# A change to a kernel

A Trainium2 kernel in Tile for eight cores. Each change is traced through the code before it is run; then its result is given, and at the end why.

## The inputs

From the reference program:

~~~python
kernel_name = 'mk_conv_attn_hybrid_d2_conv_nchw128_8ac8be'
~~~

The reference program's inputs, by name, type and shape, before any split over the cores:

~~~text
x: bfloat16 [4, 128, 64, 64]
L0_conv_mask: bfloat16 [4, 1, 256, 256]
L1_attn_W_qkv: bfloat16 [128, 384]
L1_attn_b_qkv: bfloat16 [384]
L1_attn_W_proj: bfloat16 [128, 128]
L1_attn_b_proj: bfloat16 [128]
L1_ffn_gate_w: bfloat16 [64, 128]
L1_ffn_gate_b: bfloat16 [64]
L1_ffn_weight1: bfloat16 [64, 129, 512]
L1_ffn_weight2: bfloat16 [64, 513, 128]
~~~

## The kernel

This version passes the check below.

~~~python
import math
import ml_dtypes
import numpy as np
import concourse.bass as bass
from concourse import mybir
from concourse.kernels.custom_comms.mesh import (
    tile_mesh_allgather_device,
    tile_mesh_alltoall_device,
)
F32 = mybir.dt.float32
BF = mybir.dt.bfloat16
I16 = mybir.dt.int16
AF = mybir.ActivationFunctionType
OP = mybir.AluOpType
AX = mybir.AxisListType
GROUPS = [list(range(8))]
LOG2E = 1.0 / math.log(2.0)
QSCALE = 128.0 * LOG2E / math.sqrt(128.0)
ESCALE = math.log(2.0) / 128.0
CENTER = math.log2(1.00085)
IBIAS = 128.0 * (127.0 - math.log2(3.0) - CENTER)
DVE_SLOTS = (2, 6, 10)
DVE_PERIOD = 11
LOOKAHEAD = 2
def input_shard_spec():
    return {
        "x": (("core_a", "core_b"), None, None, None),
        "L1_ffn_weight1": (("core_a", "core_b", "hbm"), None, None),
        "L1_ffn_weight2": (("core_a", "core_b", "hbm"), None, None),
    }
def _bf(a):
    return np.asarray(a, dtype=np.float32).astype(ml_dtypes.bfloat16)
def kernel(tc, ins, outs):
    nc = tc.nc
    out = outs[0]
    pid = nc.partition_id()
    half = pid % 2
    eye = nc.inline_tensor(_bf(np.eye(128)), name="c_eye")
    cen = np.eye(128, dtype=np.float32) - 1.0 / 128.0
    cenb_d = nc.inline_tensor(_bf(cen), name="c_cenb")
    cenf_d = nc.inline_tensor(cen.astype(np.float32), name="c_cenf")
    gm = np.kron(np.eye(32), np.full((4, 4), 0.25)).astype(np.float32)
    gmat_d = nc.inline_tensor(gm, name="c_gmat")
    tri = np.zeros((32, 32), np.float32)
    for a in range(32):
        for b in range(32):
            if abs(a - b) <= 1:
                tri[a, b] = 1.0
    tri_d = nc.inline_tensor(tri, name="c_tri")
    fl = np.ones((2, 18, 32), np.float32)
    fl[0, 0] = 0.0
    fl[1, 17] = 0.0
    flp = np.ones((2, 5 * 128), np.float32)
    flp[:, :576] = fl.reshape(2, 576)
    flag_d = nc.inline_tensor(
        np.ascontiguousarray(flp.reshape(2, 5, 128).transpose(0, 2, 1)), name="c_flag"
    )
    vm = np.ones((128, 3), np.float32)
    vm[0::32, 0] = 0.0
    vm[31::32, 1] = 0.0
    vm_d = nc.inline_tensor(vm, name="c_vm")
    with tc.sbuf_pool(name="keep", bufs=1) as kp, tc.sbuf_pool(
        name="work", bufs=2
    ) as wk, tc.psum_pool(name="ps", bufs=1) as pp:
        s0cm = tc.sbuf_pool(name="stage0", bufs=1)
        s0 = s0cm.__enter__()
        def sc(shape=(128, 1024), dt=F32):
            return pp.tile(list(shape), dt, tag="sc", bufs=3, name="sc")
        X = s0.tile([128, 64, 64], BF, name="X")
        xs = ins["x"][0]
        for q in range(4):
            eng = (nc.sync, nc.scalar)[q % 2]
            eng.dma_start(out=X[:, 16 * q : 16 * q + 16, :], in_=xs[:, 16 * q : 16 * q + 16, :])
        xm = s0.tile([128, 32, 64], BF, name="xm")
        nc.sync.dma_start(out=xm[:], in_=xs[:, bass.ds(half * 32, 32), :])
        flag = kp.tile([128, 5], F32, name="flag")
        nc.sync.dma_start(out=flag[:], in_=flag_d[bass.ds(half, 1), :, :].rearrange("a p k -> p (a k)"))
        vmask = kp.tile([128, 3], F32, name="vmask")
        nc.sync.dma_start(out=vmask[:], in_=vm_d[:, :])
        ident = kp.tile([128, 128], BF, name="ident")
        nc.sync.dma_start(out=ident[:], in_=eye[:, :])
        cenb = kp.tile([128, 128], BF, name="cenb")
        nc.sync.dma_start(out=cenb[:], in_=cenb_d[:, :])
        cenf = kp.tile([128, 128], F32, name="cenf")
        nc.sync.dma_start(out=cenf[:], in_=cenf_d[:, :])
        gmat = s0.tile([128, 128], F32, name="gmat")
        nc.scalar.dma_start(out=gmat[:], in_=gmat_d[:, :])
        tri_t = s0.tile([32, 32], F32, name="tri_t")
        nc.scalar.dma_start(out=tri_t[:], in_=tri_d[:, :])
        mrow = s0.tile([32, 256], BF, name="mrow")
        nc.scalar.dma_start(
            out=mrow[:], in_=ins["L0_conv_mask"][0, 0].rearrange("(i s) w -> i s w", s=8)[:, 0, :]
        )
        wqkv = kp.tile([128, 128, 3], BF, name="wqkv")
        nc.sync.dma_start(out=wqkv[:], in_=ins["L1_attn_W_qkv"][:, :].rearrange("e (n w) -> e n w", w=3))
        bqkv = kp.tile([128, 3], BF, name="bqkv")
        nc.sync.dma_start(out=bqkv[:], in_=ins["L1_attn_b_qkv"][:].rearrange("(p w) -> p w", w=3))
        wproj = kp.tile([128, 128], BF, name="wproj")
        nc.sync.dma_start(out=wproj[:], in_=ins["L1_attn_W_proj"][:, :])
        bproj = kp.tile([128, 1], BF, name="bproj")
        nc.sync.dma_start(out=bproj[:], in_=ins["L1_attn_b_proj"][:].rearrange("(p w) -> p w", w=1))
        gw = kp.tile([64, 128], BF, name="gw")
        nc.sync.dma_start(out=gw[:], in_=ins["L1_ffn_gate_w"][:, :])
        gb = kp.tile([64, 1], BF, name="gb")
        nc.sync.dma_start(out=gb[:], in_=ins["L1_ffn_gate_b"][:].rearrange("(p w) -> p w", w=1))
        b1r = kp.tile([8, 512], BF, name="b1r")
        b2r = kp.tile([8, 128], BF, name="b2r")
        W1, W2 = ins["L1_ffn_weight1"], ins["L1_ffn_weight2"]
        nc.scalar.dma_start(out=b1r[:], in_=W1[:, 128, :])
        nc.scalar.dma_start(out=b2r[:], in_=W2[:, 512, :])
        onesb = kp.tile([128, 128], BF, name="onesb")
        nc.vector.memset(onesb[:], 1.0)
        twosb = kp.tile([128, 32], BF, name="twosb")
        nc.vector.memset(twosb[:], 2.0)
        meanb = kp.tile([128, 128], BF, name="meanb")
        nc.vector.memset(meanb[:], 1.0 / 128.0)
        meanf = kp.tile([128, 128], F32, name="meanf")
        nc.vector.memset(meanf[:], 1.0 / 128.0)
        onesf = kp.tile([32, 128], F32, name="onesf")
        nc.vector.memset(onesf[:], 1.0)
        eps5 = kp.tile([128, 1], F32, name="eps5")
        nc.vector.memset(eps5[:], 1e-5)
        wq = kp.tile([128, 128], BF, name="wq")
        wkk = kp.tile([128, 128], BF, name="wkk")
        wv = kp.tile([128, 128], BF, name="wv")
        for w, t in enumerate((wq, wkk, wv)):
            nc.gpsimd.tensor_copy(out=t[:], in_=wqkv[:, :, w])
        bqk = kp.tile([128, 3], F32, name="bqk")
        nc.gpsimd.tensor_copy(out=bqk[:], in_=bqkv[:])
        nc.vector.tensor_scalar(
            out=bqk[:, 0:1], in0=bqkv[:, 0:1], scalar1=QSCALE, scalar2=None, op0=OP.mult
        )
        bpe = kp.tile([128, 1], F32, name="bpe")
        pt = sc()
        nc.tensor.matmul(pt[:, 0:1], lhsT=wproj[:], rhs=bqkv[:, 2:3], start=True, stop=True)
        nc.vector.tensor_tensor(out=bpe[:], in0=pt[:, 0:1], in1=bproj[:], op=OP.add)
        gwT = kp.tile([128, 64], F32, name="gwT")
        pt = sc((128, 2048), BF)
        nc.tensor.transpose(pt[:, 0:64], gw[:], ident[0:64, 0:64])
        for c in range(4):
            nc.tensor.transpose(pt[:, 64 + 8 * c : 72 + 8 * c], b1r[:, 128 * c : 128 * c + 128], ident[0:8, 0:8])
        nc.tensor.transpose(pt[:, 96:104], b2r[:], ident[0:8, 0:8])
        nc.vector.tensor_copy(out=gwT[:], in_=pt[:, 0:64])
        b1 = kp.tile([128, 4, 8], F32, name="b1")
        nc.vector.tensor_copy(out=b1[:].rearrange("p c e -> p (c e)"), in_=pt[:, 64:96])
        b2 = kp.tile([128, 8], F32, name="b2")
        nc.vector.tensor_copy(out=b2[:], in_=pt[:, 96:104])
        gbf = kp.tile([64, 1], F32, name="gbf")
        nc.vector.tensor_copy(out=gbf[:], in_=gb[:])
        mpad = s0.tile([32, 34], F32, name="mpad")
        nc.gpsimd.memset(mpad[:], 0.0)
        nc.gpsimd.tensor_copy(out=mpad[:, 1:33], in_=mrow[:].rearrange("p (j s) -> p j s", s=8)[:, :, 0])
        mj = s0.tile([32, 32], F32, name="mj")
        nc.gpsimd.tensor_tensor(out=mj[:], in0=mpad[:, 0:32], in1=mpad[:, 1:33], op=OP.add)
        nc.gpsimd.tensor_tensor(out=mj[:], in0=mj[:], in1=mpad[:, 2:34], op=OP.add)
        md = s0.tile([32, 32, 32], F32, name="md")
        nc.gpsimd.tensor_tensor(
            out=md[:],
            in0=tri_t[:].unsqueeze(2).broadcast_to((32, 32, 32)),
            in1=mj[:].unsqueeze(1).broadcast_to((32, 32, 32)),
            op=OP.mult,
        )
        pt = sc()
        mdf = md[:].rearrange("p (i r) j -> p r i j", r=8)
        for s in range(2):
            nc.tensor.matmul(pt[:, 512 * s : 512 * s + 512], lhsT=onesf[:], rhs=mdf[:, 4 * s : 4 * s + 4], start=True, stop=True)
        mm = s0.tile([128, 1024], BF, name="mm")
        nc.vector.tensor_scalar(out=mm[:], in0=pt[:], scalar1=0.0, scalar2=None, op0=OP.is_equal)
        st = s0.tile([128, 8, 6], F32, name="st")
        Xf = X[:].rearrange("p a b -> p (a b)")
        for q in range(8):
            nc.vector.bn_stats(out=st[:, q, :], in_=Xf[:, 512 * q : 512 * q + 512])
        mv = s0.tile([128, 4], F32, name="mv")
        nc.vector.bn_aggr(out=mv[:, 0:2], in_=st[:].rearrange("p a b -> p (a b)"))
        nc.vector.tensor_tensor(out=mv[:, 2:3], in0=mv[:, 0:1], in1=mv[:, 0:1], op=OP.mult)
        nc.vector.tensor_tensor(out=mv[:, 1:2], in0=mv[:, 1:2], in1=mv[:, 2:3], op=OP.add)
        pt = sc()
        nc.tensor.matmul(pt[:, 0:2], lhsT=gmat[:], rhs=mv[:, 0:2], start=True, stop=True)
        gs = s0.tile([128, 6], F32, name="gs")
        nc.vector.tensor_copy(out=gs[:, 0:2], in_=pt[:, 0:2])
        nc.vector.tensor_tensor(out=gs[:, 2:3], in0=gs[:, 0:1], in1=gs[:, 0:1], op=OP.mult)
        nc.vector.tensor_tensor(out=gs[:, 2:3], in0=gs[:, 1:2], in1=gs[:, 2:3], op=OP.subtract)
        nc.scalar.activation(gs[:, 3:4], gs[:, 2:3], AF.Ln, bias=eps5[:])
        nc.scalar.activation(gs[:, 4:5], gs[:, 3:4], AF.Exp, scale=-0.5)
        nc.vector.scalar_tensor_tensor(
            out=gs[:, 5:6], in0=gs[:, 0:1], scalar=-1.0, in1=gs[:, 4:5], op0=OP.mult, op1=OP.mult
        )
        rs, nb = gs[:, 4:5], gs[:, 5:6]
        Xs = [s0.tile([128, 36, 32], BF, name=f"Xs{v}") for v in range(3)]
        for v in range(3):
            nc.gpsimd.memset(Xs[v][:], 0.0)
        Xv = X[:].rearrange("p (i a) (j b) -> p i a j b", a=2, b=2)
        nc.vector.tensor_scalar(
            out=Xs[1][:, 2:34, :], in0=Xv[:, :, 0, :, 0], scalar1=rs, scalar2=nb, op0=OP.mult, op1=OP.add
        )
        nc.scalar.activation(Xs[0][:, 2:34, 1:32], Xv[:, :, 0, 0:31, 0], AF.Identity, scale=rs, bias=nb)
        nc.gpsimd.tensor_scalar(
            out=Xs[2][:, 2:34, 0:31], in0=Xv[:, :, 0, 1:32, 0], scalar1=rs, scalar2=nb, op0=OP.mult, op1=OP.add
        )
        XQ = s0.tile([128, 2, 2, 1026], BF, name="XQ")
        nc.gpsimd.memset(XQ[:, :, :, 0:1], 0.0)
        nc.gpsimd.memset(XQ[:, :, :, 1025:1026], 0.0)
        for a in range(2):
            for b in range(2):
                src = X[:].rearrange("p (i l a) (j b) -> p a b l i j", l=8, a=2, b=2)[:, a, b]
                dst = XQ[:, a, b, 1:1025].rearrange("p (l i j) -> p l i j", l=8, i=4)
                eng = nc.vector if b == 0 else nc.gpsimd
                eng.tensor_scalar(out=dst, in0=src, scalar1=rs, scalar2=nb, op0=OP.mult, op1=OP.add)
        Qs = [s0.tile([128, 20, 32], BF, name=f"Qs{v}") for v in range(3)]
        for v in range(3):
            nc.gpsimd.tensor_copy(out=Qs[v][:], in_=Xs[v][:, bass.ds(half * 16, 20), :])
        sq = [s0.tile([128, 36, 32], BF, name=f"sq{v}") for v in range(3)]
        for v in range(3):
            nc.scalar.activation(sq[v][:], Xs[v][:], AF.Square)
        def lwin(t, u, s):
            return t[:, 1 + u : 33 + u, :].rearrange("p (i r) j -> p r i j", r=8)[:, 4 * s : 4 * s + 4]
        pt = sc()
        for s in range(2):
            n = 0
            for u in range(3):
                for v in range(3):
                    nc.tensor.matmul(
                        pt[:, 512 * s : 512 * s + 512],
                        lhsT=onesb[:],
                        rhs=lwin(sq[v], u, s),
                        start=n == 0,
                        stop=n == 8,
                    )
                    n += 1
        rn = s0.tile([128, 1024], F32, name="rn")
        nc.vector.tensor_scalar(out=rn[:], in0=pt[:], scalar1=1e-8, scalar2=None, op0=OP.max)
        nc.scalar.activation(rn[:], rn[:], AF.Ln)
        nc.scalar.activation(rn[:], rn[:], AF.Exp, scale=-0.5)
        nc.vector.scalar_tensor_tensor(out=rn[:], in0=rn[:], scalar=10.0, in1=mm[:], op0=OP.mult, op1=OP.mult)
        YT = s0.tile([128, 10, 18, 34], BF, name="YT")
        nc.gpsimd.memset(YT[:, :, :, 0:1], 0.0)
        nc.gpsimd.memset(YT[:, :, :, 33:34], 0.0)
        em = [s0.tile([128, 10, 4, 32], BF, name=f"em{i}") for i in range(2)]
        for i in range(2):
            nc.gpsimd.memset(em[i][:, 0, 0, :], 0.0)
            nc.gpsimd.memset(em[i][:, 9, 3, :], 0.0)
        for k in range(5):
            nr = 4 if k < 4 else 2
            M = 32 * nr
            pt = sc()
            for s in range(2):
                n = 0
                for u in range(3):
                    for v in range(3):
                        nc.tensor.matmul(
                            pt[:M, 512 * s : 512 * s + 512],
                            lhsT=Qs[v][:, 4 * k + u : 4 * k + u + nr, :],
                            rhs=lwin(Xs[v], u, s),
                            start=n == 0,
                            stop=n == 8,
                        )
                        n += 1
            S = wk.tile([128, 1024], F32, name="S")
            mx = wk.tile([128, 4], F32, name="mx")
            nc.vector.tensor_tensor_reduce(
                out=S[:M], in0=pt[:M], in1=rn[:M], scale=1.0, scalar=-3.0e38,
                op0=OP.mult, op1=OP.max, accum_out=mx[:M, 0:1],
            )
            nc.vector.tensor_scalar(out=mx[:M, 1:2], in0=mx[:M, 0:1], scalar1=-1.0, scalar2=None, op0=OP.mult)
            ee = wk.tile([128, 1024], BF, name="ee")
            nc.scalar.activation(ee[:M], S[:M], AF.Exp, bias=mx[:M, 1:2], accum_out=mx[:M, 2:3])
            nc.vector.reciprocal(out=mx[:M, 3:4], in_=mx[:M, 2:3])
            nc.vector.tensor_tensor(out=mx[:M, 3:4], in0=mx[:M, 3:4], in1=flag[:M, k : k + 1], op=OP.mult)
            e = em[k % 2]
            nc.vector.scalar_tensor_tensor(
                out=e[:M, 1:9].rearrange("p r a b -> p (r a b)"), in0=ee[:M], scalar=mx[:M, 3:4], in1=mm[:M],
                op0=OP.mult, op1=OP.mult,
            )
            nc.gpsimd.tensor_copy(out=e[:M, 0, 1:4, :], in_=e[:M, 8, 0:3, :])
            nc.gpsimd.tensor_copy(out=e[:M, 9, 0:3, :], in_=e[:M, 1, 1:4, :])
            pt = sc((128, 16, 128), BF)
            for r in range(10):
                nc.tensor.transpose(pt[:, r, :M], e[:M, r].rearrange("p a b -> p (a b)"), ident[:M, :M])
            nc.vector.tensor_copy(
                out=YT[:, :, 4 * k : 4 * k + nr, 1:33],
                in_=pt[:, 0:10, :M].rearrange("p r (a b) -> p r a b", b=32),
            )
        XT = s0.tile([128, 2, 4, 8, 128], BF, name="XT")
        n = 0
        for a in range(2):
            for v, (b, off, mk) in enumerate(((1, 0, 0), (0, 1, 2), (1, 1, 2), (0, 2, 1))):
                pt = sc((128, 16, 128), BF)
                for lc in range(8):
                    o = 128 * lc + off
                    nc.tensor.transpose(pt[:, lc, :], XQ[:, a, b, o : o + 128], ident[:])
                if n % 2 == 0:
                    nc.scalar.activation(XT[:, a, v], pt[:, 0:8, :], AF.Copy, scale=vmask[:, mk : mk + 1])
                else:
                    nc.vector.tensor_scalar(
                        out=XT[:, a, v], in0=pt[:, 0:8, :], scalar1=vmask[:, mk : mk + 1], scalar2=None, op0=OP.mult
                    )
                n += 1
        R = [s0.tile([128, 8, 16, 34], BF, name=f"R{a}") for a in range(2)]
        nc.vector.tensor_tensor(out=R[0][:], in0=YT[:, 1:9, 1:17, :], in1=YT[:, 0:8, 0:16, :], op=OP.add)
        nc.vector.tensor_tensor(out=R[1][:], in0=YT[:, 1:9, 1:17, :], in1=YT[:, 2:10, 2:18, :], op=OP.add)
        T = kp.tile([128, 32, 64], F32, name="T")
        for a in range(2):
            pt = sc()
            for b in range(2):
                n = 0
                for v, off in (((1, 1), (3, 0)), ((0, 2), (2, 1)))[b]:
                    for lc in range(8):
                        nc.tensor.matmul(
                            pt[:, 512 * b : 512 * b + 512],
                            lhsT=XT[:, a, v, lc, :],
                            rhs=R[a][:, lc, :, off : off + 32],
                            start=n == 0,
                            stop=n == 15,
                        )
                        n += 1
                nc.vector.scalar_tensor_tensor(
                    out=T[:, a::2, b::2],
                    in0=pt[:, 512 * b : 512 * b + 512].rearrange("p (i j) -> p i j", j=32),
                    scalar=0.25,
                    in1=xm[:, a::2, b::2],
                    op0=OP.mult,
                    op1=OP.add,
                )
        Tf = T[:].rearrange("p a b -> p (a b)")
        z = kp.tile([128, 2048], BF, name="z")
        def layer_norm(src, cen_t, mean_t, z_out, mid):
            pt = sc()
            nc.tensor.matmul(pt[:, 0:512], lhsT=cen_t[:], rhs=src, start=True, stop=True)
            sqd = wk.tile([128, 512], mid, tag="sqd" + str(mid), name="sqd")
            nc.scalar.activation(sqd[:], pt[:, 0:512], AF.Square)
            nc.tensor.matmul(pt[:, 512:1024], lhsT=mean_t[:], rhs=sqd[:], start=True, stop=True)
            rstd = wk.tile([128, 512], F32, name="rstd")
            nc.scalar.activation(rstd[:], pt[:, 512:1024], AF.Ln, bias=eps5[:])
            nc.scalar.activation(rstd[:], rstd[:], AF.Exp, scale=-0.5)
            nc.vector.tensor_tensor(out=z_out, in0=pt[:, 0:512], in1=rstd[:], op=OP.mult)
        for c in range(4):
            tb = wk.tile([128, 512], BF, name="tb")
            nc.vector.tensor_copy(out=tb[:], in_=Tf[:, 512 * c : 512 * c + 512])
            layer_norm(tb[:], cenb, meanb, z[:, 512 * c : 512 * c + 512], BF)
        s0cm.__exit__(None, None, None)
        lpcm = tc.sbuf_pool(name="late", bufs=1, reuse_waits="tile")
        lp = lpcm.__enter__()
        w1 = lp.tile([128, 8, 512], BF, name="w1")
        w2 = lp.tile([128, 8, 4, 128], BF, name="w2")
        zall = lp.tile([128, 8, 2048], BF, name="zall")
        tile_mesh_allgather_device(tc, zall[:], z[:], "R p f -> S p R f", replica_groups=GROUPS)
        zp = lp.tile([128, 2048], BF, name="zp")
        other = (pid // 2) * 2 + 1 - half
        nc.sync.dma_start(out=zp[:], in_=zall[:, bass.ds(other, 1), :].rearrange("p a f -> p (a f)"))
        Q = lp.tile([128, 2048], BF, name="Q")
        K = lp.tile([128, 2, 2048], BF, name="K")
        V = lp.tile([128, 2, 16, 128], BF, name="V")
        V2 = lp.tile([128, 2, 16, 128], BF, name="V2")
        for c in range(2):
            pt = sc()
            for s in range(2):
                o = 1024 * c + 512 * s
                nc.tensor.matmul(pt[:, 512 * s : 512 * s + 512], lhsT=wq[:], rhs=z[:, o : o + 512], start=True, stop=True)
            nc.vector.tensor_scalar(
                out=Q[:, 1024 * c : 1024 * c + 1024], in0=pt[:], scalar1=QSCALE, scalar2=bqk[:, 0:1], op0=OP.mult, op1=OP.add
            )
        def make_kv(side, src):
            for c in range(2):
                pt = sc()
                for s in range(2):
                    o = 1024 * c + 512 * s
                    nc.tensor.matmul(pt[:, 512 * s : 512 * s + 512], lhsT=wkk[:], rhs=src[:, o : o + 512], start=True, stop=True)
                nc.scalar.activation(K[:, side, 1024 * c : 1024 * c + 1024], pt[:], AF.Identity, bias=bqk[:, 1:2])
            for c in range(2):
                pt = sc((128, 8, 128))
                for m in range(8):
                    o = 1024 * c + 128 * m
                    nc.tensor.matmul(pt[:, m, :], lhsT=src[:, o : o + 128], rhs=wv[:], start=True, stop=True)
                nc.vector.tensor_copy(out=V[:, side, 8 * c : 8 * c + 8, :], in_=pt[:])
                nc.vector.tensor_scalar(
                    out=V2[:, side, 8 * c : 8 * c + 8, :], in0=V[:, side, 8 * c : 8 * c + 8, :], scalar1=2.0, scalar2=None, op0=OP.mult
                )
        make_kv(0, z)
        make_kv(1, zp)
        for e in range(8):
            nc.sync.dma_start(out=w1[:, e, :], in_=W1[e, 0:128, :])
            nc.sync.dma_start(out=w2[:, e], in_=W2[e, 0:512, :].rearrange("(c p) o -> p c o", p=128))
        T2 = lp.tile([128, 2048], F32, name="T2")
        zT = lp.tile([128, 16, 128], BF, name="zT")
        LG = lp.tile([64, 2048], F32, name="LG")
        m8 = lp.tile([64, 4, 8], F32, name="m8")
        seq = [(qb, kc, hp) for qb in range(4) for kc in range(32) for hp in range(2)]
        acc = {}
        def scores(n):
            qb, kc, hp = seq[n]
            pt = sc((128, 2, 512))
            for j in range(2):
                h = 2 * hp + j
                nc.tensor.matmul(
                    pt[:, j, :],
                    lhsT=K[32 * h : 32 * h + 32, kc // 16, 128 * (kc % 16) : 128 * (kc % 16) + 128],
                    rhs=Q[32 * h : 32 * h + 32, 512 * qb : 512 * qb + 512],
                    start=True,
                    stop=True,
                )
            return pt
        def expo(n, pt):
            if n % DVE_PERIOD in DVE_SLOTS:
                ib = wk.tile([128, 2, 512], I16, bufs=3, name="ib")
                nc.vector.tensor_scalar(out=ib[:], in0=pt[:], scalar1=IBIAS, scalar2=0.0, op0=OP.add, op1=OP.max)
                eb = wk.tile([128, 2, 512], I16, bufs=3, name="eb")
                nc.vector.tensor_scalar(out=eb[:], in0=ib[:], scalar1=0x7F80, scalar2=None, op0=OP.bitwise_and)
                ub = wk.tile([128, 2, 512], I16, bufs=2, name="ub")
                nc.vector.tensor_scalar(
                    out=ub[:], in0=ib[:], scalar1=0x7F, scalar2=0x3F80, op0=OP.bitwise_and, op1=OP.bitwise_or
                )
                bu = wk.tile([128, 2, 512], BF, bufs=3, name="bu")
                nc.vector.tensor_tensor(out=bu[:], in0=ib[:].bitcast(BF), in1=ub[:].bitcast(BF), op=OP.mult)
                return ((eb[:].bitcast(BF), V2, twosb), (bu[:], V, onesb))
            at = wk.tile([128, 2, 512], BF, bufs=4, name="at")
            nc.scalar.activation(at[:], pt[:], AF.Exp, scale=ESCALE)
            return ((at[:], V, onesb),)
        def av(n, parts):
            qb, kc, hp = seq[n]
            if kc == 0 and hp == 0:
                acc["av"] = pp.tile([128, 512], F32, tag="av", name="av")
                acc["sm"] = pp.tile([128, 512], F32, tag="sm", name="sm")
            for i, (a, vv, on) in enumerate(parts):
                first = kc == 0 and i == 0
                last = kc == 31 and i == len(parts) - 1
                for j in range(2):
                    h = 2 * hp + j
                    nc.tensor.matmul(
                        acc["av"][32 * h : 32 * h + 32, :],
                        lhsT=vv[:, kc // 16, kc % 16, 32 * h : 32 * h + 32],
                        rhs=a[:, j, :],
                        start=first,
                        stop=last,
                    )
                for j in range(2):
                    h = 2 * hp + j
                    nc.tensor.matmul(
                        acc["sm"][32 * h : 32 * h + 32, :],
                        lhsT=on[:, 0:32],
                        rhs=a[:, j, :],
                        start=first,
                        stop=last,
                    )
        def block_end(qb):
            ri = wk.tile([128, 512], F32, name="ri")
            nc.scalar.activation(ri[:], acc["sm"][:], AF.Ln)
            nc.scalar.activation(ri[:], ri[:], AF.Exp, scale=-1.0)
            o = wk.tile([128, 512], BF, name="o")
            nc.vector.tensor_tensor(out=o[:], in0=acc["av"][:], in1=ri[:], op=OP.mult)
            pt = sc()
            nc.tensor.matmul(pt[:, 0:512], lhsT=wproj[:], rhs=o[:], start=True, stop=True)
            t2 = T2[:, 512 * qb : 512 * qb + 512]
            nc.vector.scalar_tensor_tensor(
                out=t2, in0=pt[:, 0:512], scalar=bpe[:], in1=Tf[:, 512 * qb : 512 * qb + 512], op0=OP.add, op1=OP.add
            )
            z2 = wk.tile([128, 512], F32, name="z2")
            layer_norm(t2, cenf, meanf, z2[:], F32)
            pt = sc()
            nc.tensor.matmul(pt[:64, 0:512], lhsT=gwT[:], rhs=z2[:], start=True, stop=True)
            lg = LG[:, 512 * qb : 512 * qb + 512]
            nc.vector.tensor_scalar(out=lg, in0=pt[:64, 0:512], scalar1=gbf[:], scalar2=None, op0=OP.add)
            nc.vector.max(out=m8[:, qb, :], in_=lg)
            z2b = wk.tile([128, 512], BF, name="z2b")
            nc.gpsimd.tensor_copy(out=z2b[:], in_=z2[:])
            pt = sc((128, 16, 128), BF)
            for m in range(4):
                nc.tensor.transpose(pt[:, m, :], z2b[:, 128 * m : 128 * m + 128], ident[:])
            nc.vector.tensor_copy(out=zT[:, 4 * qb : 4 * qb + 4, :], in_=pt[:, 0:4, :])
        pend = {}
        for n in range(len(seq) + LOOKAHEAD):
            if n < len(seq):
                pend[n] = expo(n, scores(n))
            m = n - LOOKAHEAD
            if m >= 0:
                av(m, pend.pop(m))
                if m % 64 == 63:
                    block_end(m // 64)
        pk = lp.tile([64, 12], F32, name="pk")
        nc.vector.memset(pk[:], 0.0)
        nc.vector.max(out=pk[:, 0:8], in_=m8[:].rearrange("p a b -> p (a b)"))
        nm = lp.tile([64, 8], F32, name="nm")
        nc.vector.tensor_scalar(out=nm[:, 0:1], in0=pk[:, 0:1], scalar1=-1.0, scalar2=None, op0=OP.mult)
        PE_ = lp.tile([64, 2048], BF, name="PE_")
        nc.scalar.activation(PE_[:], LG[:], AF.Exp, bias=nm[:, 0:1], accum_out=pk[:, 8:9])
        call = lp.tile([64, 8, 12], F32, name="call")
        tile_mesh_allgather_device(tc, call[:], pk[:], "R p f -> S p R f", replica_groups=GROUPS)
        cd = lp.tile([64, 2, 12], F32, name="cd")
        nc.vector.tensor_copy(out=cd[:], in_=call[:, bass.ds((pid // 2) * 2, 2), :])
        g8 = lp.tile([64, 8], F32, name="g8")
        nc.vector.max(out=g8[:], in_=cd[:, :, 0:8])
        nc.vector.tensor_scalar(out=nm[:, 1:2], in0=g8[:, 0:1], scalar1=-1.0, scalar2=None, op0=OP.mult)
        nc.scalar.activation(nm[:, 2:4], cd[:, :, 0], AF.Exp, bias=nm[:, 1:2])
        nc.scalar.activation(nm[:, 4:5], pk[:, 0:1], AF.Exp, bias=nm[:, 1:2])
        nc.vector.tensor_tensor(out=nm[:, 2:4], in0=nm[:, 2:4], in1=cd[:, :, 8], op=OP.mult)
        nc.vector.tensor_tensor(out=nm[:, 5:6], in0=nm[:, 2:3], in1=nm[:, 3:4], op=OP.add)
        nc.vector.reciprocal(out=nm[:, 6:7], in_=nm[:, 5:6])
        nc.vector.tensor_tensor(out=nm[:, 7:8], in0=nm[:, 6:7], in1=nm[:, 4:5], op=OP.mult)
        P = lp.tile([64, 2048], BF, name="P")
        nc.vector.scalar_tensor_tensor(
            out=P[:], in0=LG[:], scalar=g8[:, 7:8], in1=PE_[:], op0=OP.is_ge, op1=OP.mult
        )
        nc.vector.tensor_scalar(out=P[:], in0=P[:], scalar1=nm[:, 7:8], scalar2=None, op0=OP.mult)
        PT = lp.tile([128, 16, 64], BF, name="PT")
        pt = sc((128, 32, 64), BF)
        for m in range(16):
            nc.tensor.transpose(pt[:, m, :], P[:, 128 * m : 128 * m + 128], ident[0:64, 0:64])
        nc.vector.tensor_copy(out=PT[:], in_=pt[:, 0:16, :])
        pt = sc()
        for m in range(16):
            nc.tensor.matmul(pt[:, 0:64], lhsT=zT[:, m, :], rhs=PT[:, m, :], start=m == 0, stop=m == 15)
        ps_ = lp.tile([128, 8, 8], F32, name="ps_")
        nc.vector.tensor_copy(out=ps_[:].rearrange("p a b -> p (a b)"), in_=pt[:, 0:64])
        pr = lp.tile([128, 8, 8], F32, name="pr")
        tile_mesh_alltoall_device(tc, pr[:], ps_[:], "R p S f -> S p R f", replica_groups=GROUPS)
        pool = lp.tile([128, 4, 8], BF, name="pool")
        prv = pr[:].rearrange("p (b h) e -> p b h e", h=2)
        nc.vector.tensor_tensor(out=pool[:], in0=prv[:, :, 0, :], in1=prv[:, :, 1, :], op=OP.add)
        hp_ = sc((128, 4, 8, 4))
        for e in range(8):
            for c in range(4):
                nc.tensor.matmul(
                    hp_[:, c, e, :], lhsT=w1[:, e, 128 * c : 128 * c + 128], rhs=pool[:, :, e], start=True, stop=True
                )
        hs = lp.tile([128, 4, 8, 4], F32, name="hs")
        nc.vector.tensor_tensor(out=hs[:], in0=hp_[:], in1=b1[:].unsqueeze(3).broadcast_to((128, 4, 8, 4)), op=OP.add)
        hg = lp.tile([128, 4, 8, 4], BF, name="hg")
        nc.scalar.activation(hg[:], hs[:], AF.Gelu)
        op_ = sc((128, 8, 4))
        for e in range(8):
            for c in range(4):
                nc.tensor.matmul(op_[:, e, :], lhsT=w2[:, e, c, :], rhs=hg[:, c, e, :], start=c == 0, stop=c == 3)
        os_ = lp.tile([128, 4, 2, 8], F32, name="os_")
        for h in range(2):
            nc.vector.tensor_tensor(
                out=os_[:, :, h, :],
                in0=op_[:].rearrange("p e b -> p b e"),
                in1=b2[:].unsqueeze(1).broadcast_to((128, 4, 8)),
                op=OP.add,
            )
        orv = lp.tile([128, 8, 8], F32, name="orv")
        tile_mesh_alltoall_device(
            tc, orv[:], os_[:].rearrange("p b h e -> p (b h) e"), "R p S f -> S p R f", replica_groups=GROUPS
        )
        ob = lp.tile([128, 64], BF, name="ob")
        nc.vector.tensor_copy(out=ob[:], in_=orv[:].rearrange("p a b -> p (a b)"))
        pt = sc((128, 2048), BF)
        nc.tensor.transpose(pt[:64, 0:128], ob[:], ident[:])
        oe = lp.tile([64, 128], BF, name="oe")
        nc.vector.tensor_copy(out=oe[:], in_=pt[:64, 0:128])
        T3 = lp.tile([128, 2048], BF, name="T3")
        for c in range(4):
            pt = sc()
            nc.tensor.matmul(pt[:, 0:512], lhsT=oe[:], rhs=P[:, 512 * c : 512 * c + 512], start=True, stop=True)
            nc.vector.tensor_tensor(
                out=T3[:, 512 * c : 512 * c + 512], in0=pt[:, 0:512], in1=T2[:, 512 * c : 512 * c + 512], op=OP.add
            )
        every = zall
        tile_mesh_allgather_device(tc, every[:], T3[:], "R p f -> S p R f", replica_groups=GROUPS)
        ov = out[:, :, :, :].rearrange("b c h w -> c b (h w)")
        for b in range(4):
            eng = (nc.sync, nc.scalar)[b % 2]
            eng.dma_start(out=ov[:, b, :], in_=every[:, 2 * b : 2 * b + 2, :].rearrange("p a f -> p (a f)"))
        lpcm.__exit__(None, None, None)
~~~

## The check

Each version is built for the chip and then run in the instruction-level simulator with its race detector on. The run must end, and the outputs must be finite and agree with the reference within bounds. A version can fail by a data race, a semaphore race, a deadlock, NaN or inf, wrong values, a read of memory that it has not written, or a refusal by the build. The simulator fills memory that was never written with NaN and refuses most reads of bytes that still belong to an earlier tile. Tile gives a tile its slot at its first write; tiles of one tag take their slots in the order in which the code first writes them, while other ready work may be reordered; a deadlock over slots is found when the kernel is built.

## Change 1, to the kernel above

~~~diff
--- before.py
+++ after.py
@@ -19,9 +19,11 @@
 ESCALE = math.log(2.0) / 128.0
 CENTER = math.log2(1.00085)
 IBIAS = 128.0 * (127.0 - math.log2(3.0) - CENTER)
-DVE_SLOTS = (2, 6, 10)
-DVE_PERIOD = 11
-LOOKAHEAD = 2
+DVE_SLOTS = (1, 4)
+DVE_PERIOD = 7
+LAG = 2
+SLOT_OF = (0, 2, 1, 3)
+SCORE_ORDER = (((0, 0), (0, 1), (1, 2), (1, 3)), ((0, 2), (0, 3), (1, 0), (1, 1)))
 def input_shard_spec():
     return {
         "x": (("core_a", "core_b"), None, None, None),
@@ -66,6 +68,7 @@
         s0 = s0cm.__enter__()
         def sc(shape=(128, 1024), dt=F32):
             return pp.tile(list(shape), dt, tag="sc", bufs=3, name="sc")
+        nc.scalar.preload_act_table_set("natural_log_exp_and_others")
         X = s0.tile([128, 64, 64], BF, name="X")
         xs = ins["x"][0]
         for q in range(4):
@@ -383,98 +386,124 @@
         T2 = lp.tile([128, 2048], F32, name="T2")
         zT = lp.tile([128, 16, 128], BF, name="zT")
         LG = lp.tile([64, 2048], F32, name="LG")
-        m8 = lp.tile([64, 4, 8], F32, name="m8")
-        seq = [(qb, kc, hp) for qb in range(4) for kc in range(32) for hp in range(2)]
-        acc = {}
-        def scores(n):
-            qb, kc, hp = seq[n]
-            pt = sc((128, 2, 512))
-            for j in range(2):
-                h = 2 * hp + j
-                nc.tensor.matmul(
-                    pt[:, j, :],
-                    lhsT=K[32 * h : 32 * h + 32, kc // 16, 128 * (kc % 16) : 128 * (kc % 16) + 128],
-                    rhs=Q[32 * h : 32 * h + 32, 512 * qb : 512 * qb + 512],
-                    start=True,
-                    stop=True,
-                )
-            return pt
+        m8 = lp.tile([64, 8, 8], F32, name="m8")
+        acc = [pp.tile([128, 512], F32, name=f"acc{i}") for i in range(2)]
+        NP = 8 * 16
+        def scores(i):
+            qb, kp_ = divmod(i, 16)
+            tl = [sc((128, 4, 256)) for _ in range(2)]
+            for rnd in range(2):
+                for t, h in SCORE_ORDER[rnd]:
+                    kc = 2 * kp_ + t
+                    nc.tensor.matmul(
+                        tl[t][:, SLOT_OF[h], :],
+                        lhsT=K[32 * h : 32 * h + 32, kc // 16, 128 * (kc % 16) : 128 * (kc % 16) + 128],
+                        rhs=Q[32 * h : 32 * h + 32, 256 * qb : 256 * qb + 256],
+                        start=True,
+                        stop=True,
+                    )
+            return tl
         def expo(n, pt):
             if n % DVE_PERIOD in DVE_SLOTS:
-                ib = wk.tile([128, 2, 512], I16, bufs=3, name="ib")
+                ib = wk.tile([128, 4, 256], I16, bufs=2, name="ib")
                 nc.vector.tensor_scalar(out=ib[:], in0=pt[:], scalar1=IBIAS, scalar2=0.0, op0=OP.add, op1=OP.max)
-                eb = wk.tile([128, 2, 512], I16, bufs=3, name="eb")
-                nc.vector.tensor_scalar(out=eb[:], in0=ib[:], scalar1=0x7F80, scalar2=None, op0=OP.bitwise_and)
-                ub = wk.tile([128, 2, 512], I16, bufs=2, name="ub")
+                ub = wk.tile([128, 4, 256], I16, bufs=2, name="ub")
                 nc.vector.tensor_scalar(
                     out=ub[:], in0=ib[:], scalar1=0x7F, scalar2=0x3F80, op0=OP.bitwise_and, op1=OP.bitwise_or
                 )
-                bu = wk.tile([128, 2, 512], BF, bufs=3, name="bu")
+                eb = wk.tile([128, 4, 256], I16, bufs=3, name="eb")
+                nc.vector.tensor_scalar(out=eb[:], in0=ib[:], scalar1=0x7F80, scalar2=None, op0=OP.bitwise_and)
+                bu = wk.tile([128, 4, 256], BF, bufs=3, name="bu")
                 nc.vector.tensor_tensor(out=bu[:], in0=ib[:].bitcast(BF), in1=ub[:].bitcast(BF), op=OP.mult)
                 return ((eb[:].bitcast(BF), V2, twosb), (bu[:], V, onesb))
-            at = wk.tile([128, 2, 512], BF, bufs=4, name="at")
+            at = wk.tile([128, 4, 256], BF, bufs=6, name="at")
             nc.scalar.activation(at[:], pt[:], AF.Exp, scale=ESCALE)
             return ((at[:], V, onesb),)
-        def av(n, parts):
-            qb, kc, hp = seq[n]
-            if kc == 0 and hp == 0:
-                acc["av"] = pp.tile([128, 512], F32, tag="av", name="av")
-                acc["sm"] = pp.tile([128, 512], F32, tag="sm", name="sm")
-            for i, (a, vv, on) in enumerate(parts):
-                first = kc == 0 and i == 0
-                last = kc == 31 and i == len(parts) - 1
-                for j in range(2):
-                    h = 2 * hp + j
-                    nc.tensor.matmul(
-                        acc["av"][32 * h : 32 * h + 32, :],
-                        lhsT=vv[:, kc // 16, kc % 16, 32 * h : 32 * h + 32],
-                        rhs=a[:, j, :],
-                        start=first,
-                        stop=last,
-                    )
-                for j in range(2):
-                    h = 2 * hp + j
-                    nc.tensor.matmul(
-                        acc["sm"][32 * h : 32 * h + 32, :],
-                        lhsT=on[:, 0:32],
-                        rhs=a[:, j, :],
-                        start=first,
-                        stop=last,
-                    )
-        def block_end(qb):
-            ri = wk.tile([128, 512], F32, name="ri")
-            nc.scalar.activation(ri[:], acc["sm"][:], AF.Ln)
-            nc.scalar.activation(ri[:], ri[:], AF.Exp, scale=-1.0)
-            o = wk.tile([128, 512], BF, name="o")
-            nc.vector.tensor_tensor(out=o[:], in0=acc["av"][:], in1=ri[:], op=OP.mult)
-            pt = sc()
-            nc.tensor.matmul(pt[:, 0:512], lhsT=wproj[:], rhs=o[:], start=True, stop=True)
-            t2 = T2[:, 512 * qb : 512 * qb + 512]
-            nc.vector.scalar_tensor_tensor(
-                out=t2, in0=pt[:, 0:512], scalar=bpe[:], in1=Tf[:, 512 * qb : 512 * qb + 512], op0=OP.add, op1=OP.add
-            )
-            z2 = wk.tile([128, 512], F32, name="z2")
-            layer_norm(t2, cenf, meanf, z2[:], F32)
-            pt = sc()
-            nc.tensor.matmul(pt[:64, 0:512], lhsT=gwT[:], rhs=z2[:], start=True, stop=True)
-            lg = LG[:, 512 * qb : 512 * qb + 512]
-            nc.vector.tensor_scalar(out=lg, in0=pt[:64, 0:512], scalar1=gbf[:], scalar2=None, op0=OP.add)
-            nc.vector.max(out=m8[:, qb, :], in_=lg)
-            z2b = wk.tile([128, 512], BF, name="z2b")
-            nc.gpsimd.tensor_copy(out=z2b[:], in_=z2[:])
-            pt = sc((128, 16, 128), BF)
-            for m in range(4):
-                nc.tensor.transpose(pt[:, m, :], z2b[:, 128 * m : 128 * m + 128], ident[:])
-            nc.vector.tensor_copy(out=zT[:, 4 * qb : 4 * qb + 4, :], in_=pt[:, 0:4, :])
+        def av(i, pair):
+            qb, kp_ = divmod(i, 16)
+            A = acc[qb % 2]
+            for t in range(2):
+                kc = 2 * kp_ + t
+                for p, (a, vv, on) in enumerate(pair[t]):
+                    first = kc == 0 and p == 0
+                    last = kc == 31 and p == len(pair[t]) - 1
+                    for h in range(4):
+                        nc.tensor.matmul(
+                            A[32 * h : 32 * h + 32, 0:256],
+                            lhsT=vv[:, kc // 16, kc % 16, 32 * h : 32 * h + 32],
+                            rhs=a[:, SLOT_OF[h], :],
+                            start=first,
+                            stop=last,
+                        )
+                    for h in range(4):
+                        nc.tensor.matmul(
+                            A[32 * h : 32 * h + 32, 256:512],
+                            lhsT=on[:, 0:32],
+                            rhs=a[:, SLOT_OF[h], :],
+                            start=first,
+                            stop=last,
+                        )
+        def block_steps(qb):
+            A = acc[qb % 2]
+            cols = slice(256 * qb, 256 * qb + 256)
+            ln_s = wk.tile([128, 256], F32, name="ln_s")
+            ri = wk.tile([128, 256], F32, name="ri")
+            o = wk.tile([128, 256], BF, name="o")
+            sqd = wk.tile([128, 256], F32, name="sqd2")
+            z2 = wk.tile([128, 256], F32, name="z2")
+            z2b = wk.tile([128, 256], BF, name="z2b")
+            t2 = T2[:, cols]
+            def s0_():
+                nc.scalar.activation(ln_s[:], A[:, 256:512], AF.Ln)
+                nc.scalar.activation(ri[:], ln_s[:], AF.Exp, scale=-1.0)
+            def s1_():
+                nc.vector.tensor_tensor(out=o[:], in0=A[:, 0:256], in1=ri[:], op=OP.mult)
+            def s2_():
+                nc.tensor.matmul(A[:, 0:256], lhsT=wproj[:], rhs=o[:], start=True, stop=True)
+            def s3_():
+                nc.vector.scalar_tensor_tensor(
+                    out=t2, in0=A[:, 0:256], scalar=bpe[:], in1=Tf[:, cols], op0=OP.add, op1=OP.add
+                )
+            def s4_():
+                nc.tensor.matmul(A[:, 256:512], lhsT=cenf[:], rhs=t2, start=True, stop=True)
+            def s5_():
+                nc.scalar.activation(sqd[:], A[:, 256:512], AF.Square)
+            def s6_():
+                nc.tensor.matmul(A[:, 0:256], lhsT=meanf[:], rhs=sqd[:], start=True, stop=True)
+            def s7_():
+                nc.scalar.activation(ri[:], A[:, 0:256], AF.Ln, bias=eps5[:])
+                nc.scalar.activation(ri[:], ri[:], AF.Exp, scale=-0.5)
+            def s8_():
+                nc.vector.tensor_tensor(out=z2[:], in0=A[:, 256:512], in1=ri[:], op=OP.mult)
+                nc.gpsimd.tensor_copy(out=z2b[:], in_=z2[:])
+            def s9_():
+                nc.tensor.matmul(A[:64, 0:256], lhsT=gwT[:], rhs=z2[:], start=True, stop=True)
+                Ab = A[:, 256:512].bitcast(BF)
+                for m in range(2):
+                    nc.tensor.transpose(Ab[:, 128 * m : 128 * m + 128], z2b[:, 128 * m : 128 * m + 128], ident[:])
+            def s10_():
+                lg = LG[:, cols]
+                nc.vector.tensor_scalar(out=lg, in0=A[:64, 0:256], scalar1=gbf[:], scalar2=None, op0=OP.add)
+                nc.vector.max(out=m8[:, qb, :], in_=lg)
+                nc.vector.tensor_copy(
+                    out=zT[:, 2 * qb : 2 * qb + 2, :].rearrange("p a b -> p (a b)"), in_=A[:, 256:512].bitcast(BF)[:, 0:256]
+                )
+            return [s0_, s1_, s2_, s3_, s4_, s5_, s6_, s7_, s8_, s9_, s10_]
         pend = {}
-        for n in range(len(seq) + LOOKAHEAD):
-            if n < len(seq):
-                pend[n] = expo(n, scores(n))
-            m = n - LOOKAHEAD
+        todo = []
+        for i in range(NP + LAG):
+            if i < NP:
+                tl = scores(i)
+                pend[i] = [expo(2 * i + t, tl[t]) for t in range(2)]
+            m = i - LAG
             if m >= 0:
                 av(m, pend.pop(m))
-                if m % 64 == 63:
-                    block_end(m // 64)
+            if todo:
+                todo.pop(0)()
+            if m >= 0 and m % 16 == 15:
+                todo += block_steps(m // 16)
+        for f in todo:
+            f()
         pk = lp.tile([64, 12], F32, name="pk")
         nc.vector.memset(pk[:], 0.0)
         nc.vector.max(out=pk[:, 0:8], in_=m8[:].rearrange("p a b -> p (a b)"))
~~~

### Trace

1. Hunks, in order.
 - Constants: `DVE_SLOTS = (1, 4)`, period 7, `LAG = 2`, `SLOT_OF`, `SCORE_ORDER`.
 - `nc.scalar.preload_act_table_set("natural_log_exp_and_others")`.
 - `m8` becomes [64,8,8]; tags `av` and `sm` become `acc0` and `acc1`, [128,512] F32.
 - `scores` works on two `sc` tiles [128,4,256] and 256 query columns.
 - `expo` changes shapes and bufs (`ib` 3 to 2, `at` 4 to 6).
 - `av` puts numerator and denominator into the two halves of one `acc` tile.
 - `block_end` becomes eleven steps that reuse `A`, spread by `todo`.

2. PSUM space. `sc` is 128x1024 F32, 4 KiB or two banks, three times: six banks. `acc0` and `acc1` take one bank each, so eight in all. Before, `av` and `sm` held those last two. The space fits exactly.

3. SBUF space. `at` grows by 2 x 2 KiB and `ib` loses 2 KiB. The block tiles halve in width, and the fp32 `sqd` of `layer_norm` is no longer allocated. There is no growth to sum.

4. Do the pools deadlock? At trip i, pairs i-2, i-1 and i are live before `av(i-2)` runs: at most six `at` tiles against `bufs=6`. Among six consecutive n, residues 1 and 4 mod 7 occur at most twice, so `eb` and `bu` with three slots suffice. `ib` and `ub` are consumed inside `expo`. Each `sc` tile is released by its exponent, which depends on no later tile. Closed.

5. Score writes. Slots are 1 KiB, so slots 0,1 are one bank and 2,3 the next. `SLOT_OF` gives h0 and h2 the first bank, h1 and h3 the second. These heads are different row tiles (K rows 32h), which the Trainium skill's PSUM page says must not write one bank at the same time. Call the tiles A and B. Round 0 issues A0(h0), A1(h1), B0(h2), B1(h3); round 1 issues A0(h2), A1(h3), B0(h0), B1(h1). Can A0(h2) overlap A0(h0)? Row group 2 is still busy with B0(h2) until that ends, and the tensor engine page says matmuls start and end in program order, so A0(h0) ends first. The same argument covers A1, B0 and B1. What remains is that Tile may move ready matmuls while tile B awaits its slot, leaving A0(h2) without B0(h2) ahead of it. The printed lines do not decide that; it stays a possible bank conflict.

6. Block-step timing. Block 0 finishes at m=15; steps are appended after that trip's pop, so s0_ runs at m=16 and s10_ at m=26. `acc[0]` is next written by block 2 at m=32. Block 7 finishes at m=127, the last trip, and `for f in todo` runs its eleven steps. `cols` reach 256x7+256=2048, `zT` index 16 and `m8` row 7. All eight rows of `m8` are written before `pk` reads 64 values. Closed.

7. Operands in the steps. `A[:, 256:512].bitcast(BF)` starts at byte 1024; two 128-column transposes write even, unit-step runs, and s10_ reads the same 256 bf16. GpSimd reads only `z2`, in SBUF. Every matmul in s2_ to s9_ is a single start/stop, so clearing bits in the bank harms no open sum; data in the other half survives because only bits are cleared. In s4_, writing 256:512 follows the Ln read in s0_. Legal.

8. Activation table. The set name is one the ScalarE page lists as holding both exp and ln. Whether the builder method accepts it cannot be read here; nothing printed speaks against it.

9. The accumulation in `av`. For kc=0, p=0: `first = kc == 0 and p == 0` is True for both inner loops. Loop one writes `A[32*h:32*h+32, 0:256]` for h=0..3 with `start=True`; loop two writes `A[32*h:32*h+32, 256:512]`, also with `start=True`. Both halves are columns of one 2 KiB bank, and for each h the same 32-partition quadrant. Are both groups open at once? Yes: numerator and denominator both run to kc=31.

10. Following the bits for quadrant 0. Numerator start: bits of the bank cleared, columns 0:256 written and set. Denominator start: the Trainium skill's PSUM page says `first_mm` clears the whole bank on the quadrants written, so columns 0:256 lose their bits while keeping data; columns 256:512 are set. The next numerator matmul has `start=False` and finds bits clear, so it overwrites the kc=0, p=0 product. From then on columns 0:256 accumulate normally. Middle trip kc=16: both halves add. Last trip kc=31: both add. Result: the denominator covers all 32 key chunks, the numerator lacks the first part.

11. Size per block. Block qb starts at n=32qb, with n%7 = 0,4,1,5,2,6,3,0. In blocks 1 and 2 the first chunk takes the two-part vector path, so only the `eb` x `V2` part is lost; in the other six all of chunk 0, 128 of 4096 keys, is lost. Before the change `av` and `sm` were separate banks, so each start cleared only its own group. No instruction between the starts restores the bits, and PE order is fixed by queue, so the loss occurs on nearly any order; swapping the halves would merely damage the denominator instead.

12. Does it reach the outputs? `o = A[:,0:256] * ri` uses the short numerator with the full sum; `t2`, the gate logits and `T3` inherit it. Everything stays finite. The error is roughly one chunk in 32 of the attention term, softened by the residual `Tf`; the printed lines do not give the tolerance or the weight scale, so it could stay within bounds.

13. Weighing. The lost first chunk is certain from the bits; the row-tile conflict is only possible under reordering. The forecast is finite but wrong values, with some chance that the residual hides the error.

Verdict before the run: it gives wrong values (chance of passing: 30 in 100).

### Result

The version failed with a data race.

~~~text
concourse.bass_interp.WorkerRaceCondition: Worker process crashed during simulation: 1 (exit code 1), 2 (exit code 1), 3 (exit code 1), 4 (exit code 1), 5 (exit code 1), 6 (exit code 1), 7 (exit code 1), 8 (exit code 1)
Worker 1 raised bass_rust.PsumBankConflict: PSUM bank conflict (core 0): PE WRITE(sc_810) and the earlier PE WRITE(sc_810) both use PSUM bank 2, partitions 0-31, and nothing orders them: the earlier instruction is PE instruction #695 and engine PE is only synchronized with PE instructions through #661. PSUM collision: two Tensor Engine matmuls from different row tiles (stationary operands at SBUF partitions 0 and 64, tiling mode 32x128) write the same PSUM bank quadrant (partitions 0-127 and 0-127) without ordering. The PE array runs different row tiles of one tiling mode concurrently; on trn2 [cut]
Prior Instruction I-812 :  PE Matmult wait:S[Activation_88]>=33 out=[dt.float32@sc_810_set:[[1024, 128], [1, 256]]] in=[dt.bfloat16@Q_716_set:[[2048, 32], [1, 256]], dt.bfloat16@K_717_set:[[4096, 32], [1, 128]]] start_tensor_calc=True stop_tensor_calc=True tile_size=(32, 128) tile_position=(0, 0) ldweights=False  layer=timed_kernel
Current Instruction I-816 :  PE Matmult out=[dt.float32@sc_810_set+256:[[1024, 128], [1, 256]]] in=[dt.bfloat16@Q_716_set+131072:[[2048, 32], [1, 256]], dt.bfloat16@K_717_set+262144:[[4096, 32], [1, 128]]] start_tensor_calc=True stop_tensor_calc=True tile_size=(32, 128) tile_position=(64, 0) ldweights=False  layer=timed_kernel
Prior Instruction Traceback:
File "kernel.py", line 496, in kernel
tl = scores(i)
File "kernel.py", line 398, in scores
nc.tensor.matmul(
E
~~~

## Trying a fix

Step 5 found it: I-812 is h0 and I-816 h2, row tiles 0 and 64, both in PSUM bank 2 of sc_810. Queue order does not order them. `SLOT_OF[h]` set it off; each bank needs one head. Steps 9 and 10 found the second fault, the denominator's `start=first`.

~~~diff
--- before.py
+++ after.py
@@ -397,5 +397,5 @@
                     kc = 2 * kp_ + t
                     nc.tensor.matmul(
-                        tl[t][:, SLOT_OF[h], :],
+                        tl[h // 2][:, SLOT_OF[2 * t + h % 2], :],
                         lhsT=K[32 * h : 32 * h + 32, kc // 16, 128 * (kc % 16) : 128 * (kc % 16) + 128],
                         rhs=Q[32 * h : 32 * h + 32, 256 * qb : 256 * qb + 256],
@@ -425,23 +425,26 @@
             for t in range(2):
                 kc = 2 * kp_ + t
-                for p, (a, vv, on) in enumerate(pair[t]):
-                    first = kc == 0 and p == 0
-                    last = kc == 31 and p == len(pair[t]) - 1
-                    for h in range(4):
-                        nc.tensor.matmul(
-                            A[32 * h : 32 * h + 32, 0:256],
-                            lhsT=vv[:, kc // 16, kc % 16, 32 * h : 32 * h + 32],
-                            rhs=a[:, SLOT_OF[h], :],
-                            start=first,
-                            stop=last,
-                        )
-                    for h in range(4):
-                        nc.tensor.matmul(
-                            A[32 * h : 32 * h + 32, 256:512],
-                            lhsT=on[:, 0:32],
-                            rhs=a[:, SLOT_OF[h], :],
-                            start=first,
-                            stop=last,
-                        )
+                for hp in range(2):
+                    for p, (a, vv, on) in enumerate(pair[hp]):
+                        first = kc == 0 and p == 0
+                        last = kc == 31 and p == len(pair[hp]) - 1
+                        for j in range(2):
+                            h = 2 * hp + j
+                            nc.tensor.matmul(
+                                A[32 * h : 32 * h + 32, 0:256],
+                                lhsT=vv[:, kc // 16, kc % 16, 32 * h : 32 * h + 32],
+                                rhs=a[:, SLOT_OF[2 * t + j], :],
+                                start=first,
+                                stop=last,
+                            )
+                        for j in range(2):
+                            h = 2 * hp + j
+                            nc.tensor.matmul(
+                                A[32 * h : 32 * h + 32, 256:512],
+                                lhsT=on[:, 0:32],
+                                rhs=a[:, SLOT_OF[2 * t + j], :],
+                                start=False,
+                                stop=last,
+                            )
         def block_steps(qb):
             A = acc[qb % 2]
~~~

Each score bank now holds one head for two key chunks, so one row tile writes it. In every quadrant the numerator's start clears the bank's bits, and the denominator's first product then overwrites. Tile counts and PSUM space stay the same. The arithmetic itself closes, so passing is likely. Chance of passing: 77 in 100.

The patched version stopped with an error in the simulator.

~~~text
concourse.bass_interp.WorkerFailure: Worker process crashed during simulation: 1 (exit code 1), 2 (exit code 1), 3 (exit code 1), 4 (exit code 1), 5 (exit code 1), 6 (exit code 1), 7 (exit code 1), 8 (exit code 1)
Worker 1 raised RuntimeError: I-1444: start=False matmul into acc0_808 outside an open accumulation group in that PSUM bank (none started, already stopped, or the data belongs to another group): missing start=True?
(The other workers' errors are in this exception's `raised`, and on stderr.)
~~~

### A second try, on top of the first

The bank conflict no longer shows and the simulator got further; the first patch fell short at the groups' end. Counted from sc_810 in program order, with tiles and instructions sharing one numbering, `av(15)` begins at I-1434 and its t=1 matmuls at I-1442. There kc is 31 and `last` is True. I-1442 and I-1443 are the numerators of h0 and h1, and their `stop=last` closes each group. I-1444 is the h0 denominator, with `start=False`, in the same half of the work: the same bank and quadrant of acc0_808, already stopped. The change's sharing of one bank, together with the first patch's single start, made both halves one group per quadrant, so it needs a single stop too, on the final denominator. The numerator must therefore carry `stop=False`. Every block and quadrant passes through these lines.

~~~diff
--- before.py
+++ after.py
@@ -436,5 +436,5 @@
                                 rhs=a[:, SLOT_OF[2 * t + j], :],
                                 start=first,
-                                stop=last,
+                                stop=False,
                             )
                         for j in range(2):
~~~

Each quadrant now has one start, on its first numerator, and one stop, on its final denominator, which is its last matmul in program order. The first denominators had already passed the group test, so the group is followed across both halves of the bank. Remaining risks are a complaint when `s1_` reads numerator columns that no matmul stopped directly, and the block steps, which had not run yet. Counts and space are unchanged. Chance of passing: 80 in 100.

The patched version passed the check.

The run confirms that the patched version passes with one head per score bank and one start and one stop per quadrant and block. It was not run on a chip. No run tested the numerator's loss alone. Both faults are cured, and by the first try's lines. The second try changes only a stop flag. The PSUM page measures that flag as without effect on trn2, so the second try only satisfies the simulator's group test. `av` gives up its runs of four heads, now two at a time.

## Why change 1 failed

The Trainium skill's PSUM page decides the first fault: different row tiles may not write one bank concurrently, and software must order them. Before the change `pt[:, j, :]`, 512 fp32 wide, gave each head a bank.

The second fault falls under that page's zero region: a start clears the bits of the whole bank in its quadrants, so two sums open there share one start. The simulator adds that a stop closes both. Separate `av` and `sm` banks had allowed each its own pair.

On a chip, the PSUM page measured such pairs raising error 1004. Harm is therefore likely. This spacing, with row group 2 first occupied by B0(h2), is not run, and the tensor engine page's in-order completion leaves some doubt.

The trace in hindsight. Step 5 went wrong. It cited the right rule, then closed the pair with "so A0(h0) ends first" and left only reordering by Tile. The report pairs the two writes in the written order and names no reordering as a condition. The step took in-order starts and ends, plus a busy row group, for an ordering between row tiles. It had already found two row tiles in each bank; with no semaphore between the two writes, that finding should have settled the pair.

Steps 9 to 11 hold by the PSUM page: the denominator's start clears the numerator's bits. No run shows that loss, since the first run stopped at the scores and both tries had already removed the second start. Step 13 ranked the loss first although scores run before any `av`, and it wrongly made the row-tile conflict depend on reordering. Its forecast of finite but wrong values also left out the simulator's group test. In change 1, too, the numerator's `stop=last` comes before the last denominator with `start=False`, the case that stopped the second run, so past the scores an error was likelier than wrong values.

To carry over. When a change packs matmuls of different row tiles into one PSUM bank, list each write's bank, quadrants and row tile. Do not accept queue order or an intervening matmul as the ordering between two row tiles. When two sums in different columns are open at once in one bank and quadrant, put the start only on the first matmul issued there and, for the simulator's group test, the stop only on the last.
